# A change to a kernel

A Trainium2 kernel in raw Bass. Each change is traced through the code before it is run; then its result is given, and at the end why.

## The inputs

From the reference program:

~~~python
kernel_name = 'mk_xattn_ffn_d1_seqx_r4_ad2f57'
~~~

The reference program's inputs, by name, type and shape:

~~~text
x: float32 [4, 512, 512]
ctx_2048: float32 [4, 512, 512]
L0_xattn_Wq: float32 [512, 512]
L0_xattn_bq: float32 [512]
L0_xattn_Wkv: float32 [512, 1024]
L0_xattn_bkv: float32 [1024]
L0_xattn_Wp: float32 [512, 512]
L0_xattn_bp: float32 [512]
L0_ffn_router_w: float32 [32, 512]
L0_ffn_expert_bias: float32 [32]
L0_ffn_gate_w: float32 [32, 256, 512]
L0_ffn_up_w: float32 [32, 256, 512]
L0_ffn_down_w: float32 [32, 512, 256]
L0_ffn_shared_gate_w: float32 [256, 512]
L0_ffn_shared_up_w: float32 [256, 512]
L0_ffn_shared_down_w: float32 [512, 256]
~~~

## The kernel

This version passes the check below. Parts that the changes do not touch are left out, as marked.

~~~python
import math
from contextlib import ExitStack
import concourse.bass as bass
from concourse import mybir
F32 = mybir.dt.float32
BF16 = mybir.dt.bfloat16
F16 = mybir.dt.float16
I32 = mybir.dt.int32
U32 = mybir.dt.uint32
I8 = mybir.dt.int8
U8 = mybir.dt.uint8
U16 = mybir.dt.uint16
ACT = mybir.ActivationFunctionType
ALU = mybir.AluOpType
AX = mybir.AxisListType
P = 128
ROUND = 1.5 * 2.0 ** 23
def attention_and_experts(nc, x, ctx_in, wq, wkv, wp, biases, bv, router, ebias, moe_w, out):
    T, D = x.shape
    TK = ctx_in.shape[0]
    DC = D // P
    HD = 32
    H = D // HD
    TT = T // P
    KT = TK // P
    GK = KT // DC
    E = router.shape[1] // DC
    I = D // 2
    TOP = 4
    EW = moe_w.shape[2]
    HALF = TK // 2
# ... lines 32 to 45 left out
    PAIR = 2 * H
    xn2_dram = nc.dram_tensor("xn2_dram", (T, D + E), F32, kind="Internal").ap()
    xn_dram = nc.dram_tensor("xn_dram", (T, D), F32, kind="Internal").ap()
    with ExitStack() as es:
        def sb(name, shape, dt):
            return es.enter_context(nc.sbuf_tensor(name, shape, dt))
        psS = [es.enter_context(nc.psum_tensor(f"psS{c}", [P, HALF], F32)) for c in range(2)]
        psAV = [es.enter_context(nc.psum_tensor(f"psAV{c}", [P, D], F32)) for c in range(2)]
        psT = es.enter_context(nc.psum_tensor("psT", [P, D], F32))
# ... lines 55 to 59 left out
        logits = sb("logits", [P, TT, E], F32)
# ... lines 61 to 67 left out
        part = sb("part", [P, 1], F32)
        part_i = sb("part_i", [P, 1], I32)
        own_rows = sb("own_rows", [P, SHARED], I32)
        WORDS = 50900
        mem = sb("mem", [P, WORDS], F32)
        at = [0]
        def cut(words, dt=F32):
            a = mem[:, at[0]:at[0] + words]
            at[0] += words
            assert at[0] <= WORDS, at[0]
            return a if dt == F32 else a.bitcast(dt)
        kT = cut(H * TK // 2, BF16).rearrange("p (h k) -> p h k", h=H)
        v = cut(KT * D // 2, BF16).rearrange("p (n d) -> p n d", n=KT)
# ... lines 81 to 83 left out
        bvT = cut(DC)
        svm = cut(DC)
        vmax = cut(2 * DC)[:, 0:DC]
        sv = cut(DC)
        rv = cut(DC)
        xt = cut(D)
        xr = cut(D)
        xn = cut(D)
        xnT = cut(D).rearrange("p (c t) -> p c t", c=DC)
        qst = cut(H * P // 2, BF16).rearrange("p (h j d) -> p h j d", h=H, j=4)
        q8 = cut(D // 4, I8)
        bst = cut(6)
        mv = cut(2)
        ve = [cut(1) for _ in range(2)]
        rstd = [cut(1) for _ in range(2)]
        shift = [cut(4)[:, 0:1] for _ in range(2)]
        amax, rc, rz = cut(H), cut(H), cut(H)
        sq = [cut(H) for _ in range(2)]
        nsq = [cut(H) for _ in range(2)]
        Z = [cut(H) for _ in range(2)]
        x1_stats = cut(8)
        x1_sum, x1_squares, minus_mean = x1_stats[:, 0:1], x1_stats[:, 1:2], x1_stats[:, 2:3]
        M = cut(2 * NS)
        NB = cut(NS)
        phase_start = at[0]
# ... lines 109 to 116 stand in the diff
        qT0 = mem[:, at[0]:at[0] + H * P // 2].bitcast(BF16).rearrange("p (h q) -> p h q", h=H)
        ks = [cut(D) for _ in range(2)]
        behind_keys = at[0]
        k8 = cut(D // 4, I8)
        kr = cut(D)
# ... lines 122 to 128 stand in the diff
        an = cut(D)
        anT = cut(D).rearrange("p (c t) -> p c t", c=DC)
        x1 = cut(D)
        xn2 = cut(D)
        at[0] = behind_keys
        p8 = [cut(TK // 4, U8) for _ in range(NS)]
        pT = [cut(TK // 4, U16) for _ in range(NS)]
        xn2T = cut(D).rearrange("p (c t) -> p c t", c=DC)
        qT = [qT0, cut(H * P // 2, BF16).rearrange("p (h q) -> p h q", h=H)]
        at[0] = 0
        absl, ex, u, lnu, inv, score, sel, full, prod, share = (
            cut(TT * E).rearrange("p (t e) -> p t e", t=TT) for _ in range(10))
        onehot = [cut(TT * E).rearrange("p (t e) -> p t e", t=TT) for _ in range(TOP)]
        maskb = cut(TT * E // 2, BF16)
        top8 = cut(TT * 8).rearrange("p (t k) -> p t k", t=TT)
# ... lines 144 to 179 left out
        bankK = (psP[:], psAV[1][:], psAV[0][:], psS[0][:, D:2 * D])
        bankT = psT[:]
        bankH = psP[:, 0:I]
        bankG = (psS[0][:, 0:D], psS[0][:, D:2 * D])
        bankY = (psS[1][:, 0:D], psS[1][:, D:2 * D])
# ... lines 185 to 187 left out
        def sem(name):
            return es.enter_context(nc.semaphore(name))
# ... lines 190 to 200 left out
        c_ev = sem("c_ev")
        c_tr = sem("c_tr")
# ... lines 203 to 211 left out
        k_high = sem("k_high")
        k_low = sem("k_low")
        k_mid = sem("k_mid")
        k_mm = sem("k_mm")
        k_ready = sem("k_ready")
        k_recip = sem("k_recip")
        k_rest = sem("k_rest")
# ... lines 219 to 228 left out
        q_spread = sem("q_spread")
        query_ev = sem("query_ev")
        query_mm = sem("query_mm")
        query_tr = sem("query_tr")
# ... lines 233 to 239 left out
        r_plus = sem("r_plus")
        r_soft = sem("r_soft")
        r_sqrt = sem("r_sqrt")
        router_ev = sem("router_ev")
        router_mm = sem("router_mm")
        router_tr = sem("router_tr")
        rz_ready = sem("rz_ready")
        silu_ready = sem("silu_ready")
        tokens_tr = sem("tokens_tr")
        v8_ready = sem("v8_ready")
        v_amax = sem("v_amax")
        v_top = sem("v_top")
        v_ev = sem("v_ev")
        v_mm = sem("v_mm")
        v_recip = sem("v_recip")
# ... lines 255 to 261 stand in the diff
        w_q = sem("w_q")
        wp_scaled = sem("wp_scaled")
        x1_ready = sem("x1_ready")
        x1_stored = sem("x1_stored")
        xT_ready = sem("xT_ready")
        x_again = sem("x_again")
        x_in = sem("x_in")
        xn2_ready = sem("xn2_ready")
        xn2_stored = sem("xn2_stored")
        xn_ready = sem("xn_ready")
        xn_stored = sem("xn_stored")
        xn_in = sem("xn_in")
        y_ready = sem("y_ready")
        s_top = sem("r_top")
        r_totals = sem("r_totals")
# ... lines 277 to 288 left out
        context_in = [sem(f"context_in_{i}") for i in range(4)]
        half_max = [sem(f"half_max_{i}") for i in range(2)]
        keys_moved = [sem(f"keys_moved_{i}") for i in range(2)]
        ln_ag = sem("ln_ag")
# ... lines 293 to 300 left out
        queries_moved = [sem(f"queries_moved_{i}") for i in range(2)]
# ... lines 302 to 305 left out
        def due(value):
            return not isinstance(value, int) or value > 0
        def apart(eng, value):
            if not isinstance(value, int):
                eng.sem_inc(passed, 1)
        def there(t):
            return not isinstance(t, int) or 0 <= t < TT
        def within(n):
            return not isinstance(n, int) or 0 <= n < TT * H
# ... lines 315 to 317 left out
        def hv(ap):
            return ap.rearrange("p (h d) -> p h d", h=H)
        def query_bank(t):
            return psS[1][:, D:2 * D] if isinstance(t, int) and t == 0 else psP[:]
        def pe_query(pe, t, stage):
            if not there(t):
                return
            if stage == 0:
                pe.wait_ge(xn_in, 16 * (t + 1))
                if due(t - 3):
                    pe.wait_ge(router_ev, t - 3)
                if due(t):
                    pe.wait_ge(query_ev, t)
                if due(t - 2):
                    pe.wait_ge(attn_ev, t - 2)
                for c in range(DC):
                    last = nc.tensor.transpose(psT[:, c * P:(c + 1) * P], xn[:, c * P:(c + 1) * P], ident[:])
                last.then_inc(query_tr, 1)
            else:
                c = stage - 1
                if c == 0:
                    pe.wait_ge(query_ev, t + 1)
# ... lines 340 to 344 left out
                last = nc.tensor.matmul(query_bank(t), xnT[:, c, :], wq_sb[:, c, :], start=False, stop=(c == DC - 1))
                if c == DC - 1:
                    last.then_inc(query_mm, 1)
        def pe_finish(pe, t, stage, bank):
            if not there(t):
                return
            if stage == 0:
                pe.wait_ge(attn_done, t + 1)
                pe.wait_ge(query_ev, t + 3 if not isinstance(t, int) else min(t + 3, TT))
                for c in range(DC):
                    last = nc.tensor.transpose(psT[:, c * P:(c + 1) * P], an[:, c * P:(c + 1) * P], ident[:])
                last.then_inc(attn_tr, 1)
            elif stage == 1:
                pe.wait_ge(x_again, 16 * (t + 1))
                nc.tensor.matmul(bank[:], ident[:], xr, start=True, stop=False)
# ... lines 360 to 367 left out
        def pe_route(pe, t, stage):
            if not there(t):
                return
            if stage == 0:
                pe.wait_ge(xn2_ready, t + 1)
                pe.wait_ge(attn_ev, t + 2 if not isinstance(t, int) else min(t + 2, TT))
                for c in range(DC):
                    last = nc.tensor.transpose(psT[:, c * P:(c + 1) * P], xn2[:, c * P:(c + 1) * P], ident[:])
                last.then_inc(router_tr, 1)
            else:
                pe.wait_ge(router_ev, t + 1)
                pe.wait_ge(q8_ready, t + 4 if not isinstance(t, int) else min(t + 4, TT))
# ... lines 380 to 383 left out
        def pe_step(pe, tt, l):
            n, p, h = PAIR * tt + l, l // H, l % H
            t = 2 * tt + p
            def scores(c, m, pm, hm):
                if due(m):
                    pe.wait_ge(half_max[c], m)
                for k in range(HALF // D):
                    last = nc.tensor.matmul(psS[c][:, k * D:(k + 1) * D], qT[pm][:, hm, :],
                                            kT[:, hm, c * HALF + k * D:c * HALF + (k + 1) * D],
                                            start=True, stop=True)
                last.then_inc(scores_made[c], 1)
            if there(t):
                if h == 0:
                    pe.wait_ge(queries_moved[p], 16 * (tt + 1))
                scores(0, n, p, h)
            if not isinstance(n, int) or 0 <= n - LAG < TT * H:
                ho, slot, bank = (h - LAG) % H, (l - LAG) % NS, psAV[p if h >= LAG else 1 - p]
                if isinstance(n, int) and n == LAG:
                    pe.wait_ge(v_moved, 16 * DC)
                    pe.wait_ge(wp_scaled, DC)
                pe.wait_ge(probs_ready, n - LAG + 1)
                if ho == 0 and due(t - 1):
                    pe.wait_ge(x1_ready, t - 1)
                for b in range(KT):
                    last = nc.tensor.matmul(bank[:, ho * HD:(ho + 1) * HD], pb[slot][:, b // 2, b % 2, :],
# ... lines 409 to 414 stand in the diff
            if 4 <= h < 4 + DC:
                pe_query(pe, t + 1, h - 3)
            if h == 8:
                pe_finish(pe, t - 1, 0, None)
            if h in OUT_AT:
                pe_finish(pe, t - 1, 1 + OUT_AT.index(h), psAV[1 - p])
            if h == 12:
                pe_route(pe, t - 2, 0)
            if h == 14:
                pe_route(pe, t - 2, 1)
        def act_step(act, tt, l):
            n, p, h = PAIR * tt + l, l // H, l % H
            t = 2 * tt + p
            if h == 11 and there(t - 2):
                if due(t - 1):
                    act.wait_ge(router_tr, t - 1)
                nc.scalar.activation(xn2T.rearrange("p c t -> p (c t)"), psT[:], ACT.Copy).then_inc(router_ev, 1)
            if h == 10 and there(t + 1):
                act.wait_ge(queries_moved[p], 16 * (tt + 1))
                act.wait_ge(q8_ready, t + 2)
                nc.scalar.activation(qst[:, :, 0:3, :], hv(q8).unsqueeze(2).to_broadcast([P, H, 3, HD]),
                                         ACT.Copy).then_inc(q_spread, 1)
# ... lines 437 to 443 left out
            if h == 15 and there(t - 2):
                if due(t - 1):
                    act.wait_ge(router_mm, t - 1)
                nc.scalar.activation(logits[:, t - 2, :] if isinstance(t, int)
                                         else logits[:, bass.ds(t - 2, 1), :].rearrange("p a e -> p (a e)"),
                                         psP[:, 0:E], ACT.Copy).then_inc(logits_cp, 1)
            if h == 0 and there(t + 1):
                act.wait_ge(query_tr, t + 2)
                nc.scalar.activation(xnT.rearrange("p c t -> p (c t)"), psT[:], ACT.Copy).then_inc(query_ev, 1)
            if h == 7 and there(t - 1):
# ... lines 454 to 457 left out
                nc.scalar.activation(anT.rearrange("p c t -> p (c t)"), psT[:], ACT.Copy).then_inc(attn_ev, 1)
            if h == 13 and there(t - 1):
# ... lines 460 to 465 left out
                nc.scalar.activation(x1, psAV[1 - p][:], ACT.Copy, accum_out=x1_sum).then_inc(x1_ready, 1)
            if there(t):
                slot, use = l % NS, (PAIR // NS) * tt + l // NS
                act.wait_ge(bias_ready, n + 1)
                if due(16 * use):
                    act.wait_ge(probs_moved[slot], 16 * use)
                nc.scalar.activation(p8[slot], S[slot], ACT.Exp, bias=NB[:, slot:slot + 1],
                                         scale=sq[p][:, h:h + 1], accum_out=Z[p][:, h:h + 1]).then_inc(exp_done, 1)
        def dve_mean(dve, t):
            dve.wait_ge(ln_bn, t + 1)
            apart(dve, t + 1)
            if due(3 * t):
                dve.wait_ge(ln_root[0], 3 * t)
                apart(dve, t + 1)
# ... lines 480 to 485 stand in the diff
                return
            dve.wait_ge(query_mm, t + 1)
            nc.vector.tensor_reduce(amax, hv(query_bank(t)), AX.X, ALU.max, apply_absolute_value=True).then_inc(q_amax, 1)
        def dve_whole(dve, t, p):
            if not there(t):
                return
            dve.wait_ge(q_scale, t + 1)
            nc.vector.reciprocal(rc, sq[p]).then_inc(q_recip, 1)
            dve.wait_ge(q_recip, t + 1)
            if due(t):
                dve.wait_ge(q_spread, t)
            nc.vector.scalar_tensor_tensor(hv(q8), hv(query_bank(t)), QSCALE, bc(rc, HD), ALU.mult, ALU.mult).then_inc(q8_ready, 1)
        def dve_step(dve, tt, l):
            n, p, h = PAIR * tt + l, l // H, l % H
            t = 2 * tt + p
            slot, before = l % NS, (l - 1) % NS
            if there(t):
# ... lines 503 to 508 stand in the diff
                if due(H * t):
                    dve.wait_ge(av_done, H * t)
                nc.vector.reciprocal(rz, Z[1 - p]).then_inc(rz_ready, 1)
                if due(t):
                    dve.wait_ge(rz_ready, t)
                if due(t - 1):
                    dve.wait_ge(attn_tr, t - 1)
                nc.vector.tensor_tensor(hv(an), hv(psAV[1 - p][:]), bc(rz, HD), ALU.mult).then_inc(attn_done, 1)
            if h == 8:
                dve_scale(dve, t + 1)
            if within(n - 1):
                dve.wait_ge(scores_made[1], n)
                dve.wait_ge(half_max[0], n)
                nc.vector.tensor_scalar(S[before][:, HALF:TK], psS[1][:], 1.0, M[:, 2 * before:2 * before + 1],
# ... lines 523 to 526 left out
        def pool_root(pool, k, t):
            if k == 0:
                pool.wait_ge(ln_ag, t + 1)
# ... lines 530 to 544 left out
        def pool_normal(pool, t, b):
            pool.wait_ge(ln_root[0], 3 * t + 3)
            apart(pool, t + 1)
            nc.gpsimd.tensor_scalar(x_buf[b], x_buf[b], rstd[0], shift[0], ALU.mult, ALU.add).then_inc(xn_ready, 1)
# ... lines 549 to 555 left out
        def pool_spread(pool, t):
            pool.wait_ge(q8_ready, t + 1)
            apart(pool, t + 1)
            nc.gpsimd.tensor_scalar(qst[:, :, 0:3, :], hv(q8).unsqueeze(2).to_broadcast([P, H, 3, HD]),
                                        1.0, 0.0, ALU.mult, ALU.add).then_inc(q_spread, 1)
        def pool_step(pool, tt, l):
            n, p, h = PAIR * tt + l, l // H, l % H
            t = 2 * tt + p
            if there(t):
# ... lines 565 to 575 left out
                if isinstance(n, int) and n < DC // 2:
# ... lines 577 to 579 left out
            if not isinstance(n, int) or 0 <= n - BEHIND < TT * H:
# ... lines 581 to 588 left out
                if isinstance(m, int) and m == 0:
# ... lines 590 to 600 left out
            if h == 3 and there(t - 2):
                if isinstance(t, int):
# ... lines 603 to 614 left out
        def rows(ap, t):
            return ap[t * P:(t + 1) * P, :] if isinstance(t, int) else ap[bass.ds(t * P, P), :]
        def sp_step(sp, tt, l):
            n, p, h = PAIR * tt + l, l // H, l % H
            t = 2 * tt + p
            if h == 3 and there(t + 2):
                sp.wait_ge(query_tr, t + 2)
                apart(sp, t + 2)
                sp.dma_start(xn, rows(xn_dram, t + 2)).then_inc(xn_in, 16)
            if h == 2 and there(t - 1):
# ... lines 625 to 627 left out
                sp.dma_start(xr, rows(x, t - 1)).then_inc(x_again, 16)
            if h == 5 and there(t - 2):
# ... lines 630 to 632 left out
                sp.dma_start(rows(xn2_dram, t - 2)[:, 0:D], xn2).then_inc(xn2_stored, 16)
            if h == 10 and there(t + 1):
                sp.wait_ge(q_spread, t + 2)
                apart(sp, t + 2)
                if due(H * t):
                    sp.wait_ge(scores_made[1], H * t)
                    apart(sp, H * t)
                sp.dma_start_transpose(qT[1 - p], qst.rearrange("p h j d -> p (h j d)")).then_inc(queries_moved[1 - p], 16)
# ... lines 641 to 649 left out
            if h == 15 and there(t - 1):
# ... lines 651 to 653 left out
                sp.dma_start(rows(out, t - 1), x1).then_inc(x1_stored, 16)
        def keyed(ap):
            return ap.rearrange("p (j q b) -> p j b q", b=2, q=P)
        def by_parity(ap):
            return ap.rearrange("p (j b q) -> p j b q", b=2, q=P)
        def pairs(eng, step):
            for l in range(PAIR):
                step(eng, 0, l)
            with eng.Fori(1, TT // 2 - 1) as tt:
# ... lines 663 to 668 left out
        def pool_constants(pool):
# ... lines 670 to 678 left out
            nc.gpsimd.tensor_copy(part[:], part_i[:]).then_inc(r_iota, 1)
# ... lines 680 to 710 left out
        def act_tokens(act, k, o):
# ... lines 712 to 714 left out
            nc.scalar.activation(xT[o].rearrange("p c t -> p (c t)"), bankT, ACT.Copy).then_inc(xT_ready, 1)
        def act_hidden(act, k, o):
# ... lines 717 to 719 left out
            nc.scalar.activation(hT[o].rearrange("p c t -> p (c t)"), bankH, ACT.Copy).then_inc(hT_ready, 1)
# ... lines 721 to 737 left out
        def pe_early(pe):
            pe.wait_ge(av_done, TT * H)
# ... lines 740 to 787 left out
        def act_early_out(act, k):
# ... lines 789 to 792 left out
            nc.scalar.activation(y[o], bankY[o], ACT.Copy).then_inc(y_ready, 1)
        def act_early(act):
            act.wait_ge(logits_cp, TT)
            act.wait_ge(av_done, TT * H)
            nc.scalar.activation(absl, logits[:], ACT.Abs).then_inc(r_abs, 1)
            act.wait_ge(r_abs, 1)
            nc.scalar.activation(ex, absl, ACT.Exp, scale=-1.0).then_inc(r_exp, 1)
# ... lines 800 to 814 left out
        def dve_early(dve):
# ... lines 816 to 826 left out
            dve.wait_ge(av_done, TT * H)
# ... lines 828 to 836 left out
            then(v_.tensor_tensor(prod, ex, full, ALU.subtract))
            then(v_.reciprocal(inv, u))
            then(v_.tensor_tensor(prod, prod, inv, ALU.mult))
            then(v_.tensor_scalar(sel, logits[:], 0.0, None, ALU.max))
            then(v_.tensor_scalar(token_id, count[:, 0:TT], float(P), part[:, 0:1], ALU.mult, ALU.add))
# ... lines 842 to 871 left out
            then(v_.tensor_reduce(share_sum, prod, AX.X, ALU.add))
# ... lines 873 to 879 left out
            then(v_.tensor_scalar(tiles_of, tiles_of, ROUND, ROUND, ALU.add, ALU.subtract))
            v_.tensor_tensor_scan(ends, ones_e, tiles_of, 0.0, ALU.mult, ALU.add).then_inc(r_ends, 1)
            dve.wait_ge(r_ends, 1)
            then(v_.tensor_tensor(base, ends, tiles_of, ALU.subtract))
# ... lines 884 to 889 left out
            then(v_.tensor_reduce(slotf[:, 0, :], prod, AX.X, ALU.add))
            then(v_.tensor_tensor(prod, onehot[1], sel, ALU.mult))
            then(v_.tensor_reduce(slotf[:, 1, :], prod, AX.X, ALU.add))
            gate(5)
            then(v_.tensor_tensor(prod, onehot[2], sel, ALU.mult))
            then(v_.tensor_reduce(slotf[:, 2, :], prod, AX.X, ALU.add))
            hidden(5)
            then(v_.tensor_tensor(prod, onehot[3], sel, ALU.mult))
            then(v_.tensor_reduce(slotf[:, 3, :], prod, AX.X, ALU.add))
            then(v_.tensor_scalar(slot_n, slotf, 1.0 / P, -0.5 + 0.5 / P, ALU.mult, ALU.add))
            then(v_.tensor_scalar(slot_n, slot_n, ROUND, ROUND, ALU.add, ALU.subtract))
# ... lines 901 to 944 left out
            then(v_.tensor_scalar(extraf, extraf, ROUND, ROUND, ALU.add, ALU.subtract))
# ... lines 946 to 962 left out
        def sp_early(sp):
            sp.wait_ge(av_done, TT * H)
            sp.wait_ge(router_mm, TT)
            sp.wait_ge(logits_cp, TT)
            def tokens(k):
                sp.dma_start(xg[k % MU][:, 0:D], rows(xn2_dram, k)[:, 0:D]).then_inc(own_in[k % MU], 16)
# ... lines 969 to 1015 left out
        def column(ap, k):
            return ap[:, k:k + 1] if isinstance(k, int) else ap[:, bass.ds(k, 1)]
        def later(kk, l):
            return not isinstance(kk, int) or MU * kk + l > SHARED
        def routed(eng, step, tail):
# ... lines 1021 to 1024 left out
            with eng.Fori(FIRST + 1, FIRST + GROUPS) as kk:
                for l in range(MU):
                    step(eng, kk, l)
            with eng.Fori(FIRST + GROUPS, FIRST + GROUPS + E // MU) as kk:
# ... lines 1029 to 1033 left out
        def pool_gather(pool, l, list_column):
            nc.gpsimd.indirect_dma_start(out=xg[l], out_offset=None, in_=xn2_dram,
                                         in_offset=bass.IndirectOffsetOnAxis(list_column, 0),
                                         bounds_check=T - 1, oob_is_err=False).then_inc(tokens_in[l], 16)
        def pool_add(pool, out_rows, values, landed):
            nc.gpsimd.indirect_dma_start(out=out, out_offset=bass.IndirectOffsetOnAxis(out_rows, 0),
                                         in_=values, in_offset=None, compute_op=ALU.add,
# ... lines 1041 to 1084 left out
        def weights_of(e):
            return lambda at0, n: ring[:, bass.ds((e % RING) * EW + at0, n)]
# ... lines 1087 to 1122 left out
        def dve_routed_out(dve, k, l, to=None):
            o = l % 2
            dve.wait_ge(down_mm, k + 1)
            if not isinstance(k, int):
# ... lines 1127 to 1130 left out
        def dve_tile_rows(dve, kk, l):
            k = MU * kk + l
            if isinstance(k, int):
                group = rows_by[:, kk - FIRST:kk - FIRST + 2, l]
            else:
                group = rows_by[:, bass.ds(kk - FIRST, 2), l]
                dve.wait_ge(added, 16 * (k - SHARED - 3))
            nc.vector.tensor_copy(tile_rows[l], group).then_inc(tile_rows_ready, 1)
        def dve_routed(dve, kk, l):
# ... lines 1140 to 1146 left out
                dve.wait_ge(y_ready, k - 1)
            nc.vector.tensor_copy(kept[o], xg[l][:, bass.ds(e + D, 1)]).then_inc(share_kept, 1)
            dve_tile_rows(dve, kk, l)
            dve_hid(dve, k, o)
            if later(kk, l):
                dve.wait_ge(share_kept, k - SHARED)
                dve_routed_out(dve, k - 1, (l - 1) % MU)
        def dve_end(dve, end):
            dve.wait_ge(share_kept, end - SHARED)
            dve_routed_out(dve, end - 1, 1, y_all[:, bass.ds(((end - 1) % MU) * D, D)])
            dve.wait_ge(added, 16 * (end - SHARED - 3))
            dve.sem_inc(share_kept, 1)
            dve.sem_inc(tile_rows_ready, 1)
        @block.sync
        def _(sp):
# ... lines 1162 to 1178 stand in the diff
            sp.wait_ge(bias_split, 3)
            for j in (0, 2):
                move_biases(j, bias_moved)
            sp.dma_start(ebias_sb[:], ebias.to_broadcast([P, E])).then_inc(r_bias, 16)
            def store_normal(t, b):
                sp.wait_ge(xn_ready, t + 1)
                apart(sp, t + 1)
                if due(t):
# ... lines 1187 to 1223 stand in the diff
            sp.wait_ge(xn2_stored, 16 * TT)
            sp_early(sp)
            sp_experts(sp)
            sp_end(sp)
        @block.gpsimd
        def _(pool):
            nc.gpsimd.memset(ident[:], 0.0).then_inc(constants_ready, 1)
            nc.gpsimd.memset(neghalf[:], -0.5).then_inc(constants_ready, 1)
            nc.gpsimd.memset(qst[:, :, 3, :], 0.0).then_inc(spread_zero, 1)
            nc.gpsimd.memset(ones3[:], 1.0).then_inc(constants_ready, 1)
            for b in range(2):
                nc.gpsimd.memset(kst[b][:, :, 3, :], 0.0).then_inc(constants_ready, 1)
            pool.wait_ge(constants_ready, 5)
            nc.gpsimd.affine_select(out=ident[:], in_=ident[:], compare_op=ALU.not_equal, fill=1.0, base=0,
                                        pattern=[[-1, P]], channel_multiplier=1).then_inc(constants_ready, 1)
            pool.wait_ge(constants_ready, 6)
            nc.gpsimd.tensor_copy(identb[:], ident[:]).then_inc(constants_ready, 1)
            pool_constants(pool)
            def normal(t, b):
                pool_root(pool, 0, t)
                pool_normal(pool, t, b)
            for r in range(4):
                normal(r, r)
            pool.wait_ge(spread_zero, 1)
            pool_scale(pool, 0, 0)
            pool_spread(pool, 0)
            with pool.Fori(1, GK) as g:
# ... lines 1251 to 1260 stand in the diff
            pool.wait_ge(v8_ready, DC)
            pairs(pool, pool_step)
            pool_early(pool)
# ... lines 1264 to 1315 stand in the diff
                    dve.wait_ge(k_mm, i + 1)
                    nc.vector.tensor_reduce(kamax, hv(ps), AX.X, ALU.max, apply_absolute_value=True).then_inc(k_amax, 1)
                    dve.wait_ge(k_amax, i + 1)
# ... lines 1319 to 1349 stand in the diff
                nc.vector.tensor_tensor(svm[:, col], svm[:, col], vmax[:, col], ALU.max).then_inc(v_top, 1)
                dve.wait_ge(v_top, GK - 2 + m + 1)
# ... lines 1352 to 1361 stand in the diff
                whole = bias_sb[:, j * D:(j + 1) * D]
                for r in range(3):
                    part = bias_rows[:, r, j * D:(j + 1) * D]
                    nc.vector.tensor_copy(part, whole).then_inc(bias_split if r == 2 else bias_part, 1)
                    if r < 2:
                        parts += 1
                        dve.wait_ge(bias_part, parts)
                        nc.vector.tensor_tensor(whole, whole, part, ALU.subtract).then_inc(bias_part, 1)
                        parts += 1
                        dve.wait_ge(bias_part, parts)
            keys(0)
            dve_scale(dve, 0)
            dve_whole(dve, 0, 0)
            with dve.Fori(1, GK - 1) as g:
                keys(g)
            keys(GK - 1)
# ... lines 1378 to 1381 left out
        def _(pe):
            pe.wait_ge(constants_ready, 7)
            def transpose_context(g, r):
                i = 4 * g + r
                pe.wait_ge(context_in[r], 16 * (g + 1))
                if due(i):
                    pe.wait_ge(c_ev, i)
                for c in range(DC):
                    last = nc.tensor.transpose(psT[:, c * P:(c + 1) * P], ct[r][:, c * P:(c + 1) * P], ident[:])
                last.then_inc(c_tr, 1)
            def project_keys(g, r):
                i = 4 * g + r
                pe.wait_ge(c_ev, i + 1)
                if due(i - 3):
                    pe.wait_ge(k_whole, i - 3)
                ps = bankK[r]
                for c in range(DC):
                    nc.tensor.matmul(ps, cT[:, c, r * P:(r + 1) * P], wkv_sb[:, c, 0:D], start=(c == 0), stop=False)
# ... lines 1400 to 1436 stand in the diff
def _chunks(a):
    import numpy as np
    return np.ascontiguousarray(a.reshape(-1, P, a.shape[-1]).transpose(1, 0, 2).reshape(P, -1))
def kernel(**inputs):
    import numpy as np
    import concourse.bacc as bacc
    from concourse.bass_utils import run_bass_kernel_spmd as run
    a = {k: np.asarray(v) for k, v in inputs.items()}
    x = a["x"]
    D = x.shape[-1]
    def expert(gate, up, down):
        return np.concatenate([_chunks(np.concatenate([gate.T, up.T], axis=1)), _chunks(down.T)], axis=1)
    routed = [expert(*w) for w in zip(a["L0_ffn_gate_w"], a["L0_ffn_up_w"], a["L0_ffn_down_w"])]
    shared = expert(a["L0_ffn_shared_gate_w"], a["L0_ffn_shared_up_w"], a["L0_ffn_shared_down_w"])
    bkv = a["L0_xattn_bkv"]
    arrays = {
        "x": x.reshape(-1, D),
        "ctx_in": a["ctx_2048"].reshape(-1, D),
# ... lines 1455 to 1458 left out
        "bv": bkv[D:].reshape(-1, P).T,
# ... lines 1460 to 1473 left out
~~~

## The check

Each version is built for the chip and then run in the instruction-level simulator with its race detector on. The run must end, and the outputs must be finite and agree with the reference within bounds. A version can fail by a data race, a semaphore race, a deadlock, NaN or inf, wrong values, a read of memory that it has not written, or a refusal by the build. The simulator fills memory that was never written with NaN and refuses most reads of bytes that still belong to an earlier tile.

## Change 1, to the kernel above

~~~diff
--- before.py
+++ after.py
@@ -109,8 +109,9 @@
         ct = [cut(D) for _ in range(4)]
         cT = cut(DC * 4 * P).rearrange("p (c t) -> p c t", c=DC)
         vTb = mem[:, phase_start:phase_start + DC * TK // 2].bitcast(BF16).rearrange("p (c t) -> p c t", c=DC)
-        bias_sb = mem[0:1, at[0]:at[0] + 3 * D]
-        bias_rows = mem[0:1, at[0] + 3 * D:at[0] + 3 * 3 * D].bitcast(BF16)[:, 0:9 * D].rearrange(
+        bias_at = H * TK // 2
+        bias_sb = mem[0:1, bias_at:bias_at + 3 * D]
+        bias_rows = mem[0:1, bias_at + 3 * D:bias_at + 3 * 3 * D].bitcast(BF16)[:, 0:9 * D].rearrange(
             "p (r n) -> p r n", r=3)
         vT = cut(DC * TK).rearrange("p (c t) -> p c t", c=DC)
         vT8 = cut(DC * TK // 4, I8).rearrange("p (c t) -> p c t", c=DC)
@@ -122,7 +123,7 @@
         kamax, ksc, krc = cut(H), cut(H), cut(H)
         kst = [cut(H * P // 2, BF16).rearrange("p (h j d) -> p h j d", h=H, j=4) for _ in range(2)]
         wkv_sb = cut(DC * 2 * D).rearrange("p (c n) -> p c n", c=DC)
-        x_buf = (xt, xr, cut(D), vT8[:, DC - 1, :].bitcast(F32))
+        x_buf = (xt, xr, cut(D), logits[:].rearrange("p t e -> p (t e)"))
         at[0] = phase_start
         pb = [cut(TK // 2, BF16).rearrange("p (j b q) -> p j b q", b=2, q=P) for _ in range(NS)]
         S = [cut(TK) for _ in range(NS)]
@@ -255,7 +256,6 @@
         v_scale = sem("v_scale")
         v_whole = sem("v_whole")
         v_moved = sem("v_moved")
-        v_whole_act = sem("v_whole_act")
         w_k = sem("w_k")
         w_kv = sem("w_kv")
         w_p = sem("w_p")
@@ -409,6 +409,9 @@
                                             v[:, b, ho * HD:(ho + 1) * HD], start=(b == 0), stop=(b == KT - 1))
                 last.then_inc(av_done, 1)
             if within(n - 1):
+                if isinstance(n, int) and n == 1:
+                    for b in range(2):
+                        pe.wait_ge(keys_moved[b], 16 * KT // 2)
                 scores(1, n - 1, p if h else 1 - p, (h - 1) % H)
             if h == 2:
                 pe_query(pe, t + 1, 0)
@@ -480,6 +483,8 @@
             nc.vector.bn_aggr(mv, bst).then_inc(ln_ag, 1)
         def dve_stats(dve, t, b):
             dve.wait_ge(x_in, 16 * (t + 1))
+            if due(t):
+                dve.wait_ge(ln_ag, t)
             nc.vector.bn_stats(bst, x_buf[b]).then_inc(ln_bn, 1)
         def dve_scale(dve, t):
             if not there(t):
@@ -503,6 +508,8 @@
                 dve.wait_ge(scores_made[0], n + 1)
                 if due(n - NS + 1):
                     dve.wait_ge(exp_done, n - NS + 1)
+                if isinstance(n, int) and n < DC:
+                    dve.wait_ge(v8_ready, n + 1)
                 nc.vector.tensor_scalar(S[slot][:, 0:HALF], psS[0][:], 1.0, None, ALU.mult, ALU.max,
                                             accum_out=M[:, 2 * slot:2 * slot + 1]).then_inc(half_max[0], 1)
             if h == LAG and there(t - 1):
@@ -1162,17 +1169,25 @@
             sp.dma_start(bias_sb, biases).then_inc(bias_in, 16)
             sp.dma_start(ct[0], rows(ctx_in, 0)).then_inc(context_in[0], 16)
             wkv_chunks = wkv.rearrange("(c p) n -> p c n", p=P)
-            sp.dma_start(wkv_sb[:, :, 0:D], wkv_chunks[:, :, 0:D]).then_inc(w_k, 16)
             for r in range(1, 4):
                 sp.dma_start(ct[r], rows(ctx_in, r)).then_inc(context_in[r], 16)
+            sp.dma_start(wkv_sb[:, :, D:2 * D], wkv_chunks[:, :, D:2 * D]).then_inc(w_kv, 16)
+            sp.dma_start(bvT, bv).then_inc(w_kv, 16)
+            sp.dma_start(x_buf[0], rows(x, 0)).then_inc(x_in, 16)
+            sp.dma_start(wkv_sb[:, :, 0:D], wkv_chunks[:, :, 0:D]).then_inc(w_k, 16)
+            def load_context(g, r):
+                i = 4 * g + r
+                sp.wait_ge(c_tr, i + 1)
+                apart(sp, i + 1)
+                nxt = ctx_in[bass.ds((i + 4) * P, P), :] if not isinstance(i, int) else rows(ctx_in, i + 4)
+                sp.dma_start(ct[r], nxt).then_inc(context_in[r], 16)
             def move_biases(j, moved):
                 for r in range(3):
                     sp.dma_start(bias3[r:r + 1, j * D:(j + 1) * D], bias_rows[:, r, j * D:(j + 1) * D]).then_inc(moved, 16)
             sp.wait_ge(bias_split, 1)
             move_biases(1, key_bias_moved)
-            sp.dma_start(wkv_sb[:, :, D:2 * D], wkv_chunks[:, :, D:2 * D]).then_inc(w_kv, 16)
-            sp.dma_start(bvT, bv).then_inc(w_kv, 16)
-            sp.dma_start(x_buf[0], rows(x, 0)).then_inc(x_in, 16)
+            for r in range(4):
+                load_context(0, r)
             sp.dma_start(wq_sb, wq.rearrange("(c p) n -> p c n", p=P)).then_inc(w_q, 16)
             sp.dma_start(wp_sb, wp.rearrange("(c p) n -> p c n", p=P)).then_inc(w_p, 16)
             sp.dma_start(router_sb, router.rearrange("p (c e) -> p c e", c=DC)).then_inc(w_p, 16)
@@ -1187,37 +1202,46 @@
                     sp.wait_ge(xn_stored, 16 * t)
                     apart(sp, t)
                 sp.dma_start(rows(xn_dram, t), x_buf[b]).then_inc(xn_stored, 16)
-            def keys(g, prefetch):
+            def normals(g, last=False):
                 for r in range(4):
                     i = 4 * g + r
-                    if prefetch:
-                        sp.wait_ge(c_tr, i + 1)
-                        apart(sp, i + 1)
-                        nxt = ctx_in[bass.ds((i + 4) * P, P), :] if not isinstance(i, int) else rows(ctx_in, i + 4)
-                        sp.dma_start(ct[r], nxt).then_inc(context_in[r], 16)
                     if due(i):
                         store_normal(i - 1, (r - 1) % 4)
                     sp.wait_ge(x_in, 16 * (i + 1))
                     apart(sp, i + 1)
-                    if prefetch or r < 3:
+                    if not (last and r == 3):
                         sp.dma_start(x_buf[(r + 1) % 4], rows(x, i + 1)).then_inc(x_in, 16)
-                    sp.wait_ge(k_low, i + 1)
-                    apart(sp, i + 1)
-                    dst = kT[:, :, bass.ds(i * P, P)] if not isinstance(i, int) else kT[:, :, i * P:(i + 1) * P]
-                    sp.dma_start_transpose(dst, kst[r % 2].rearrange("p h j d -> p (h j d)")).then_inc(keys_moved[r % 2], 16)
+            def move_keys(g, r):
+                i = 4 * g + r
+                sp.wait_ge(k_low, i + 1)
+                apart(sp, i + 1)
+                dst = kT[:, :, bass.ds(i * P, P)] if not isinstance(i, int) else kT[:, :, i * P:(i + 1) * P]
+                sp.dma_start_transpose(dst, kst[r % 2].rearrange("p h j d -> p (h j d)")).then_inc(keys_moved[r % 2], 16)
+            def keys(g, prefetch):
+                for r in range(4):
+                    if prefetch:
+                        load_context(g + 1, r)
+                    if r >= 1:
+                        move_keys(g, r - 1)
+                move_keys(g, 3)
+            normals(0)
+            sp.dma_start(xn, rows(xn_dram, 0)).then_inc(xn_in, 16)
             keys(0, True)
-            sp.dma_start(xn, rows(xn_dram, 0)).then_inc(xn_in, 16)
-            with sp.Fori(1, GK - 1) as g:
+            with sp.Fori(1, GK - 2) as g:
+                normals(g)
                 keys(g, True)
-            keys(GK - 1, False)
-            sp.wait_ge(q_spread, 1)
-            sp.dma_start_transpose(qT[0], qst.rearrange("p h j d -> p (h j d)")).then_inc(queries_moved[0], 16)
+            normals(GK - 2)
+            keys(GK - 2, False)
+            normals(GK - 1, True)
             store_normal(TT - 1, 3)
             sp.wait_ge(query_tr, 1)
             sp.wait_ge(xn_stored, 16 * TT)
             sp.dma_start(xn, rows(xn_dram, 1)).then_inc(xn_in, 16)
+            sp.wait_ge(q_spread, 1)
+            sp.dma_start_transpose(qT[0], qst.rearrange("p h j d -> p (h j d)")).then_inc(queries_moved[0], 16)
+            keys(GK - 1, False)
             for m in range(DC):
-                sp.wait_ge((v_whole, v_whole_act)[m % 2], m // 2 + 1)
+                sp.wait_ge(v_whole, m + 1)
                 sp.dma_start_transpose(v[:, :, m * P:(m + 1) * P], vTb[:, m, :]).then_inc(v_moved, 16)
             pairs(sp, sp_step)
             sp.wait_ge(x1_stored, 16 * TT)
@@ -1251,10 +1275,10 @@
                 for r in range(4):
                     normal(4 * g + r, r)
             pool.wait_ge(c_tr, KT)
-            for m in range(0, DC, 2):
+            for m in range(DC):
                 pool.wait_ge(v8_ready, m + 1)
                 if m == 2:
-                    pool.wait_ge(v_mm, 4 * GK)
+                    pool.wait_ge(k_mm, KT)
                 nc.gpsimd.tensor_scalar(by_parity(vTb[:, m, :]), keyed(vT8[:, m, :]),
                                             1.0, 0.0, ALU.mult, ALU.add).then_inc(v_whole, 1)
             pool.wait_ge(w_p, 32)
@@ -1264,52 +1288,84 @@
             pool_routed(pool)
         @block.scalar
         def _(act):
-            def keys(g):
-                for r in range(4):
-                    i = 4 * g + r
-                    act.wait_ge(c_tr, i + 1)
-                    if r == 0:
-                        if due(4 * g):
-                            act.wait_ge(v_mm, 4 * g)
-                        if due(4 * g):
-                            act.wait_ge(k_mm, 4 * g)
-                    nc.scalar.activation(cT[:, :, r * P:(r + 1) * P],
-                                             psT[:].rearrange("p (c t) -> p c t", c=DC), ACT.Copy).then_inc(c_ev, 1)
-                    if r >= 2:
-                        parts(g, r - 2)
-                parts(g, 2)
-                parts(g, 3)
+            def context(g, r):
+                i = 4 * g + r
+                act.wait_ge(c_tr, i + 1)
+                if due(i - 3):
+                    act.wait_ge(k_mm, i - 3)
+                nc.scalar.activation(cT[:, :, r * P:(r + 1) * P],
+                                         psT[:].rearrange("p (c t) -> p c t", c=DC), ACT.Copy).then_inc(c_ev, 1)
+            def evacuate_values(g):
                 for m in range(DC):
-                    if due(4 * g + m + 1):
-                        act.wait_ge(v_mm, 4 * g + m + 1)
+                    act.wait_ge(v_mm, 4 * g + m + 1)
                     if m == 0:
                         act.wait_ge(w_kv, 32)
                     dst = vT[:, m, bass.ds(g * D, D)] if not isinstance(g, int) else vT[:, m, g * D:(g + 1) * D]
                     nc.scalar.activation(dst, psS[m % 2][:, 0:D], ACT.Identity, bias=bvT[:, m:m + 1]).then_inc(v_ev, 1)
-            def parts(g, r):
+            def high(g, r):
                 i = 4 * g + r
                 act.wait_ge(k_ready, i + 1)
                 if due(16 * (2 * g + r // 2)):
                     act.wait_ge(keys_moved[r % 2], 16 * (2 * g + r // 2))
                 act.wait_ge(constants_ready, 5)
                 nc.scalar.activation(kst[r % 2][:, :, 0, :], hv(ks[r % 2]), ACT.Copy).then_inc(k_high, 1)
-                act.wait_ge(k_rest, i + 1)
+            def middle(g, r):
+                act.wait_ge(k_rest, 4 * g + r + 1)
                 nc.scalar.activation(kst[r % 2][:, :, 1, :], hv(kr), ACT.Copy).then_inc(k_mid, 1)
-            keys(0)
-            act.wait_ge(query_tr, 1)
-            nc.scalar.activation(xnT.rearrange("p c t -> p (c t)"), psT[:], ACT.Copy).then_inc(query_ev, 1)
-            with act.Fori(1, GK) as g:
+            def whole_values(m):
+                act.wait_ge(v_recip, m + 1)
+                nc.scalar.activation(vT8[:, m, :], vT[:, m, :], ACT.Identity, scale=rv[:, m:m + 1]).then_inc(v8_ready, 1)
+            def keys(g, first=False, last=False):
+                evacuate_values(g)
+                for r in range(4):
+                    if not last:
+                        context(g + 1, r)
+                    else:
+                        whole_values(r)
+                    if r >= 1:
+                        middle(g, r - 1)
+                    if first and r == 3:
+                        act.wait_ge(query_tr, 1)
+                        nc.scalar.activation(xnT.rearrange("p c t -> p (c t)"), psT[:], ACT.Copy).then_inc(query_ev, 1)
+                    high(g, r)
+                middle(g, 3)
+            for r in range(4):
+                context(0, r)
+            keys(0, first=True)
+            with act.Fori(1, GK - 1) as g:
                 keys(g)
-            act.wait_ge(c_tr, KT)
-            for m in range(1, DC, 2):
-                act.wait_ge(v8_ready, m + 1)
-                nc.scalar.activation(by_parity(vTb[:, m, :]), keyed(vT8[:, m, :]), ACT.Copy).then_inc(v_whole_act, 1)
+            keys(GK - 1, last=True)
             pairs(act, act_step)
             act_early(act)
             routed(act, act_routed, act_end)
         @block.vector
         def _(dve):
+            def rest(g, r):
+                dve.wait_ge(k_high, 4 * g + r + 1)
+                if due(4 * g + r):
+                    dve.wait_ge(k_low, 4 * g + r)
+                nc.vector.tensor_tensor(hv(kr), hv(ks[r % 2]), kst[r % 2][:, :, 0, :], ALU.subtract).then_inc(k_rest, 1)
+            def low(g, r):
+                dve.wait_ge(k_mid, 4 * g + r + 1)
+                nc.vector.tensor_tensor(kst[r % 2][:, :, 2, :], hv(kr), kst[r % 2][:, :, 1, :],
+                                            ALU.subtract).then_inc(k_low, 1)
             def keys(g):
+                last = isinstance(g, int) and g == GK - 1
+                first = isinstance(g, int) and g == 0
+                for m in range(DC):
+                    dve.wait_ge(v_ev, 4 * g + m + 1)
+                    part = vT[:, m, bass.ds(g * D, D)] if not isinstance(g, int) else vT[:, m, g * D:(g + 1) * D]
+                    nc.vector.tensor_reduce((svm if first else vmax)[:, m:m + 1], part, AX.X, ALU.max,
+                                                apply_absolute_value=True).then_inc(v_amax, 1)
+                    if last:
+                        values(m)
+                    dve_stats(dve, 4 * g + m, m)
+                    dve_mean(dve, 4 * g + m)
+                if not last:
+                    dve.wait_ge(v_amax, 4 * g + DC)
+                    if not first:
+                        nc.vector.tensor_tensor(svm, svm, vmax, ALU.max).then_inc(v_top, 1)
+                        dve.wait_ge(v_top, g)
                 for r in range(4):
                     i = 4 * g + r
                     ps = bankK[r]
@@ -1319,31 +1375,16 @@
                     nc.vector.tensor_scalar(ksc, kamax, 1.0 / 127.0, 1e-8, ALU.mult, ALU.max).then_inc(k_scale, 1)
                     dve.wait_ge(k_scale, i + 1)
                     nc.vector.reciprocal(krc, ksc).then_inc(k_recip, 1)
+                    if r >= 1:
+                        rest(g, r - 1)
                     dve.wait_ge(k_recip, i + 1)
                     nc.vector.tensor_tensor(hv(k8), hv(ps), bc(krc, HD), ALU.mult).then_inc(k_whole, 1)
                     dve.wait_ge(k_whole, i + 1)
                     nc.vector.tensor_tensor(hv(ks[r % 2]), hv(k8), bc(ksc, HD), ALU.mult).then_inc(k_ready, 1)
-                    dve_stats(dve, i, r)
-                    dve.wait_ge(k_high, i + 1)
-                    nc.vector.tensor_tensor(hv(kr), hv(ks[r % 2]), kst[r % 2][:, :, 0, :], ALU.subtract).then_inc(k_rest, 1)
-                    dve_mean(dve, i)
-                    dve.wait_ge(k_mid, i + 1)
-                    nc.vector.tensor_tensor(kst[r % 2][:, :, 2, :], hv(kr), kst[r % 2][:, :, 1, :],
-                                                ALU.subtract).then_inc(k_low, 1)
-                for m in range(DC):
-                    last = isinstance(g, int) and g == GK - 1
-                    first = isinstance(g, int) and g == 0
-                    dve.wait_ge(v_ev, 4 * g + m + 1)
-                    part = vT[:, m, bass.ds(g * D, D)] if not isinstance(g, int) else vT[:, m, g * D:(g + 1) * D]
-                    nc.vector.tensor_reduce((svm if first else vmax)[:, m:m + 1], part, AX.X, ALU.max,
-                                                apply_absolute_value=True).then_inc(v_amax, 1)
-                    if last:
-                        values(m)
-                if not last:
-                    dve.wait_ge(v_amax, 4 * g + DC)
-                    if not first:
-                        nc.vector.tensor_tensor(svm, svm, vmax, ALU.max).then_inc(v_top, 1)
-                        dve.wait_ge(v_top, g)
+                    if r >= 1:
+                        low(g, r - 1)
+                rest(g, 3)
+                low(g, 3)
             def values(m):
                 col = slice(m, m + 1)
                 dve.wait_ge(v_amax, KT + m - DC + 1)
@@ -1352,10 +1393,6 @@
                 nc.vector.tensor_scalar(sv[:, col], svm[:, col], 1.0 / 127.0, 1e-8, ALU.mult, ALU.max).then_inc(v_scale, 1)
                 dve.wait_ge(v_scale, m + 1)
                 nc.vector.reciprocal(rv[:, col], sv[:, col]).then_inc(v_recip, 1)
-                dve.wait_ge(v_recip, m + 1)
-                if m == DC - 1:
-                    dve.wait_ge(xn_stored, 16 * TT)
-                nc.vector.tensor_scalar(vT8[:, m, :], vT[:, m, :], rv[:, col], None, ALU.mult).then_inc(v8_ready, 1)
             dve.wait_ge(bias_in, 16)
             parts = 0
             for j in (1, 0, 2):
@@ -1400,37 +1437,39 @@
                 if isinstance(i, int) and i == 0:
                     pe.wait_ge(key_bias_moved, 48)
                 nc.tensor.matmul(ps, ones3[:], bias3[:, D:2 * D], start=False, stop=True).then_inc(k_mm, 1)
-            def keys(g):
-                transpose_context(g, 0)
-                for r in range(4):
-                    if r < 3:
-                        transpose_context(g, r + 1)
-                    if r == 0 and isinstance(g, int):
-                        pe.wait_ge(w_k, 16)
-                    project_keys(g, r)
-                if isinstance(g, int):
+            def keys(g, last=False):
+                pe.wait_ge(c_ev, 4 * g + 4)
+                if isinstance(g, int) and g == 0:
                     pe.wait_ge(w_kv, 32)
                 for m in range(DC):
                     if due(4 * g + m - 1):
                         pe.wait_ge(v_ev, 4 * g + m - 1)
                     for c in range(DC):
-                        last = nc.tensor.matmul(psS[m % 2][:, 0:D], wkv_sb[:, c, D + m * P:D + (m + 1) * P],
-                                                cT[:, c, :], start=(c == 0), stop=(c == DC - 1))
-                    last.then_inc(v_mm, 1)
+                        value = nc.tensor.matmul(psS[m % 2][:, 0:D], wkv_sb[:, c, D + m * P:D + (m + 1) * P],
+                                                 cT[:, c, :], start=(c == 0), stop=(c == DC - 1))
+                    value.then_inc(v_mm, 1)
+                if isinstance(g, int) and g == 0:
+                    pe.wait_ge(w_k, 16)
+                for r in range(4):
+                    project_keys(g, r)
+                    if not last:
+                        transpose_context(g + 1, r)
+            for r in range(4):
+                transpose_context(0, r)
             keys(0)
-            pe.wait_ge(c_ev, 4)
+            pe.wait_ge(c_ev, 8)
             pe_query(pe, 0, 0)
             pe.wait_ge(w_q, 16)
             pe.wait_ge(bias_moved, 96)
             for stage in range(1, DC + 1):
                 pe_query(pe, 0, stage)
-            with pe.Fori(1, GK) as g:
+            with pe.Fori(1, GK - 1) as g:
                 keys(g)
-            pe.wait_ge(c_ev, KT)
+            keys(GK - 1, last=True)
             pe.wait_ge(k_whole, KT)
             pe.wait_ge(v_ev, 4 * GK)
             for b in range(2):
-                pe.wait_ge(keys_moved[b], 16 * KT // 2)
+                pe.wait_ge(keys_moved[b], 16 * KT // 4)
             pairs(pe, pe_step)
             pe_early(pe)
             routed(pe, pe_routed, pe_end)
~~~

### Trace

Step 1. Hunks in order.
- Constants: `bias_sb` and `bias_rows` move to `bias_at = H * TK // 2`, partition 0.
- `x_buf[3]` becomes `logits`.
- `v_whole_act` is dropped.
- `pe_step`: the wait on all of `keys_moved` moves to n == 1, before `scores(1, 0, ...)`.
- `dve_stats` gains `ln_ag` ≥ t.
- `dve_step` gains `v8_ready` ≥ n + 1 for n < DC.
- sync: weight loads are reordered; `load_context`, `normals` and `move_keys` are split; `qT[0]` is now moved before `keys(GK - 1, False)`.
- Pool: all four `vTb` slices, with `k_mm` before m == 2.
- ScalarE: values, contexts, high and middle parts are interleaved; it also writes `vT8`.
- VectorE: value maxima and layer statistics come before the key loop; `rest`/`low` lag one tile.
- PE: values before keys; the next group's transposes are interleaved.

Step 2. Sizes. The bank layout and `ctx_2048` are consistent with D = 512, TK = 2048, DC = 4, H = 16, KT = 16, GK = 4, HALF = 1024; the pairing of `normals` with `store_normal(TT - 1, 3)` gives TT = 16. `logits` must then hold 512 words per partition, so E = 32 is needed. E's value is not printed; the steps below do not rest on it.

Step 3. Do the moved biases fit and die in time? `bias_at` = 16384 is the first word of `v`, which has 16·512/2 = 4096 words. `bias_sb` takes 1536, and `bias_rows` takes 9·512 BF16 = 2304 words, ending at 3840. The first write of `v` is the transpose after `v_whole`. That follows `v8_ready`, which needs `v_mm` of group 3, issued by PE after `pe.wait_ge(bias_moved, 96)` and `key_bias_moved` 48. Closed by those waits.

Step 4. `vTb` lies over `ct` (words 0..2047 from `phase_start`) and `cT` (2048..4095). Slices m = 0, 1 cover `ct`; `pool.wait_ge(c_tr, KT)` covers all 16 transposes. Slices 2, 3 cover `cT`; `pool.wait_ge(k_mm, KT)` covers every projection, and the value matmuls precede them on PE, whose matmuls complete in program order (the Trainium skill, TensorE). No conflict here.

Step 5. Does `x_buf[3]` in `logits` outlive its use? The last store reads it, then `sp.wait_ge(xn_stored, 16 * TT)` precedes the load of `xn` row 1. The first `logits` copy is at t = 2, h = 15, far behind that query. Ordered.

Step 6. Can the earlier wait of 16·16//4 = 64 per parity be met by the wrong tiles? Scores with c = 0 read tiles 0..7, four per parity, so 64. `high` for tile i waits for `keys_moved` of every earlier tile of its parity before filling `kst`, so a later move cannot be in flight with an earlier one of the same parity. At n = 1 the full 128 is waited before keys 8..15 are read. Sound.

Step 7. Startup order on sync. Context group 0 and `w_kv` are issued before any wait; `load_context(0, r)` needs `c_tr` r + 1, which PE gives at the start. `normals(0)` needs `xn_ready`, from statistics after `v_ev` 1..4, supplied by PE and ScalarE with no need of later sync work. The `xn` load precedes `keys(0, True)`, so `query_tr` 1 arrives, ScalarE proceeds to `high(0, 3)`, and `k_low` 4 follows. For g = 1, contexts 8..11 were loaded in `keys(0, True)`, and 12..15 are loaded in `keys(1, True)`. No cycle appears.

Step 8. VectorE lag. At r = 1, `rest(g, 0)` reads `ks[0]` and writes `kr`; `low(g, 0)` reads `kr` after `k_mid`. Tile r = 2 overwrites `ks[0]` only after `low(g, 0)`, whose wait on `k_mid` follows `high` on ScalarE. `kr` is rewritten only after `k_low`. These are ordered among the engines.

Step 9. The `qT[0]` move. Which bytes does it write? After `vT8` comes
`qT0 = mem[:, at[0]:at[0] + H * P // 2]`, without advancing `at[0]`, and next
`ks = [cut(D) for _ in range(2)]`. `qT0` has 16·128/2 = 1024 words and the two `ks` have 2·512 = 1024 words from the same address. So `qT[0]` is exactly `ks[0]` plus `ks[1]`. The later `qT = [qT0, ...]` confirms that destination.

Step 10. When does the move now run? Sync does `normals(GK - 2)`, `keys(GK - 2, False)`, `normals(GK - 1, True)`, `store_normal(TT - 1, 3)`, waits `query_tr` 1 and `xn_stored` 256, loads `xn`, waits `q_spread` 1, then `sp.dma_start_transpose(qT[0], ...)`. Only afterwards comes `keys(GK - 1, False)`, with `k_low` 13..16. Known done at the move: `k_low` 12, so tiles 0..11; and `xn_ready` 16.

Step 11. Does `xn_ready` 16 imply that tiles 12..15 are finished with `ks`? In VectorE's `keys(3)`, `dve_stats(dve, 4 * g + m, m)` and `dve_mean` for t = 12..15 run in the m loop, before the r loop. So `xn_ready` 16 can come while VectorE is yet to write `ks[0]` for tile 12 with
`nc.vector.tensor_tensor(hv(ks[r % 2]), hv(k8), bc(ksc, HD), ALU.mult)`. `q_spread` 1 comes from Pool's `pool_spread(pool, 0)`, before its loop. Neither helps.

Step 12. Does the key loop wait for the move instead? The tile 12 write waits `k_mm`, `k_amax`, `k_scale`, `k_recip`, `k_whole`, none raised by sync's query move. `queries_moved[0]` is first waited in PE's `pe_step`, and by ScalarE in its step. `high(3, 2)` waits `keys_moved[0]` 112, raised by a transpose issued after the query move, but tiles 12 and 13 have been written before that anyway. Thus the DMA write of `qT[0]` is unordered with VectorE's writes of `ks` for tiles 12 and 13 and ScalarE's reads in `high`. Formerly all sixteen `k_low` waits stood before this move.

Step 13. Consequences in data: if the move lands first, `ks` overwrites the first token tile's queries; if in between, it spoils the keys. Either would give wrong values, but the overlapping accesses already have no order.

Step 14. Remaining places. `v8_ready` n + 1 in `dve_step` comes from `whole_values` on ScalarE, finished before its `pairs`, so it does not block. `whole_values` takes a per-partition scale and writes SBUF `vT8`, legal operands. The `ln_ag` wait protects `bst`.

Step 15. The finding: a DMA write to `qT[0]` over `ks` while group 3's keys are still being made, unordered on every schedule. No deadlock or build refusal was found ahead of it; wrong values are a possible consequence, ranked after. The forecast is a data race reported on those bytes.

Verdict before the run: it fails with a data race (chance of passing: 4 in 100).

### Result

The version failed with a data race.

~~~text
RaceCondition: Single-core race (core 0)
WRITE(mem) without proper synchronization with prior op READ(mem) which is DVE instruction #173, but this WRITE is only synchronized with DVE instructions through #164. The current op is SDMA packets on HWDGE queue of SP (qSPDynamicHW) engines 0,1,2,3,4,5,6,7,8,9,10,11,12,13,14,15 (#79 on engine 0).
Prior Instruction I-4405 : DVE TensorTensor wait:S[k_low]>=12 out=[dt.float32@mem_set+43600:[[50900, 128], [1, 512]]] in=[dt.float32@mem_set+42448:[[50900, 128], [1, 512]], dt.bfloat16@mem_set+88320:[[101800, 128], [128, 16], [1, 32]]] op=AluOpType.subtract  update:S[k_rest]++1
Current Instruction I-214 :  SP DmaTransposeAnt wait:S[q_spread]>=1 out=[dt.bfloat16@mem_set+84896:[[101800, 128], [128, 16], [1, 128]]] in=[dt.bfloat16@mem_set+53552:[[101800, 128], [1, 2048]]] tile_src_rows=16 tile_src_cols=128  update:S[queries_moved_0]+=16
~~~

## Trying a fix

Steps 9 to 12 found this fault. The DVE subtract waiting `k_low` >= 12 is `rest(3, 0)`; it reads `ks[0]` at word 42448, where the `qT[0]` transpose starts (84896 / 2). The repair must put `k_low` 16 before that transpose, as `keys(GK - 1, False)` does.

~~~diff
--- before.py
+++ after.py
@@ -1238,7 +1238,7 @@
             sp.wait_ge(xn_stored, 16 * TT)
             sp.dma_start(xn, rows(xn_dram, 1)).then_inc(xn_in, 16)
+            keys(GK - 1, False)
             sp.wait_ge(q_spread, 1)
             sp.dma_start_transpose(qT[0], qst.rearrange("p h j d -> p (h j d)")).then_inc(queries_moved[0], 16)
-            keys(GK - 1, False)
             for m in range(DC):
                 sp.wait_ge(v_whole, m + 1)
~~~

`k_low` 16 follows every VectorE access to `ks`, and through `k_high` every ScalarE read, so the transpose then starts on free bytes. No wait in the last key group needs `queries_moved[0]`, so no cycle arises, and space and counts stay as they were. The remaining risk is a later fault hidden so far, most likely where left-out Pool lines reuse `vTb` or `vT8`; the printed waits there look complete. Chance of passing: 88 in 100.

The patched version passed the check.

The run confirms that the swapped order passes the check in the simulator; the patched version was not run on a chip. The patch cures the fault. That the repair must use `k_low` 16 is too strict: `k_rest` 16 already follows every use of `ks`, since `rest(3, 3)` is the last of them and waits for `k_high` 16. The final `k_low` wait is the first of sync's own waits in that group that covers them all. It gives up the query move ahead of the last key group and keeps the other edits, which no run tested alone.

## Why change 1 failed

The deciding rule, that unsynced concurrent access to the same memory is a real hazard, is the Trainium skill's (Trainium Architecture — The Big Picture). VectorE makes the last group's statistics before its key loop, so a stored row shows nothing about `ks` in that loop. Before the change, the `k_low` waits in `keys(GK - 1, False)` protected the move. A chip could spoil keys or queries; not run.

The trace in hindsight. The forecast was right, and steps 9 to 12 decided it. The message names the `rest` read of `ks[0]`, a VectorE read that step 12 did not list; it listed VectorE's writes and ScalarE's reads. Its list of tiles 12 and 13 is also short: the write for tile 14 is equally unordered with the move. The write for tile 15 comes after `rest(3, 2)`, and so after the `keys_moved[0]` wait in `high(3, 2)`.

Step 7 overcounts: "from statistics after `v_ev` 1..4". `normals(0)` stores only tiles 0 to 2, so it needs `xn_ready` 3 and `v_ev` 1..3; its conclusion stands. The result settles the overlap; the patched version, which keeps the other edits, supports the remaining closures in the simulator only.

To carry over. When a DMA is moved ahead of a loop, list the waits in that loop that used to precede it, and check every buffer that shares bytes with its source or destination against what is still known to be finished.
